# A change to a kernel

A Trainium2 kernel in raw Bass. Each change is traced through the code before it is run; then its result is given, and at the end why.

## The inputs

From the reference program:

~~~python
kernel_name = 'mk_lm_tower_d2_tok_ids256_r4_7c9a2e'
~~~

The reference program's inputs, by name, type and shape:

~~~text
x: int32 [64, 256]
L0_tok_emb_table: float32 [256, 64]
L0_tok_W1: float32 [64, 128]
L0_tok_b1: float32 [64]
L0_tok_W2: float32 [64, 64]
L0_tok_b2: float32 [64]
L0_tok_gamma: float32 [64]
L0_tok_beta: float32 [64]
L0_attn_x_mix: float32 [6, 64]
L0_attn_W_r: float32 [64, 64]
L0_attn_W_k: float32 [64, 64]
L0_attn_W_v: float32 [64, 64]
L0_attn_W_o: float32 [64, 64]
L0_attn_A_w: float32 [64, 64]
L0_attn_B_w: float32 [64, 64]
L0_attn_b_w: float32 [64]
L0_attn_A_a: float32 [64, 64]
L0_attn_B_a: float32 [64, 64]
L0_attn_b_a: float32 [64]
L0_attn_A_g: float32 [64, 128]
L0_attn_B_g: float32 [128, 64]
L0_attn_k_k: float32 [64]
L0_attn_k_a: float32 [64]
L0_attn_r_k: float32 [64]
L0_attn_gn_w: float32 [64]
L0_attn_gn_b: float32 [64]
L0_ffn_gamma: float32 [64]
L0_ffn_beta: float32 [64]
L0_ffn_Wr: float32 [64, 8]
L0_ffn_br: float32 [8]
L0_ffn_W1: float32 [8, 64, 128]
L0_ffn_b1: float32 [8, 128]
L0_ffn_W2: float32 [8, 128, 64]
L0_ffn_b2: float32 [8, 64]
L1_attn_qkv_w: float32 [64, 192]
L1_attn_qkv_b: float32 [192]
L1_attn_proj_w: float32 [64, 64]
L1_attn_proj_b: float32 [64]
L1_ffn_W_gat: float32 [64, 16]
L1_ffn_att_src: float32 [4, 4]
L1_ffn_att_dst: float32 [4, 4]
L1_ffn_b_gat: float32 [16]
L1_ffn_ln_gamma: float32 [16]
L1_ffn_ln_beta: float32 [16]
L1_ffn_W1: float32 [4, 64, 128]
L1_ffn_b1: float32 [4, 128]
L1_ffn_W2: float32 [4, 128, 64]
L1_ffn_b2: float32 [4, 64]
L1_ffn_edge_index: int32 [2, 262144]
~~~

## The kernel

This version passes the check below. Parts that the changes do not touch are left out, as marked.

~~~python
from contextlib import ExitStack
import numpy as np
import concourse.bass as bass
from concourse import mybir
ALU=mybir.AluOpType; ACT=mybir.ActivationFunctionType; AX=mybir.AxisListType
F32=mybir.dt.float32; I32=mybir.dt.int32; U32=mybir.dt.uint32; BF16=mybir.dt.bfloat16
P=128; D=64; M=16384; NT=M//P; EPS=1e-5
HALVES=[(0,slice(0,D)),(1,slice(D,P))]
GI=16
AI=32
T=256; C=64; NC=T//C; LANES=2; ITERS=64//2//LANES
DECAY=-0.6065306597126334
PE_STEPS="xg proj glin zz ss vtok gtk BKt At bon G1 G2 L p2 x2 p4 x4 p8 x8 EE MKV E2 Z0 Z1 W W1T Sp0 O0 U1 Sp1 O1 U2 Sp2 O2 U3 O3 h0 yT wo".split()
ACT_STEPS="xs th za sgt tw ta t1 sq e1 e3 lnk rn V gts BKs Ats bons p2s p4s p8s EEs MKVs E2s Z0s W1Ts S1 S2 S3 Os osq lnv rstd h0s yTs".split()
# ... lines 15 to 21 stand in the diff
CW=64; NCH=RC//CW; NB=3; FPC=2
OOB=float(1<<20)
BIG=1e30
ROW=24
KBIAS=0x20000000
LOC=11; XL=7
NV=2*NT; CA=960; NCA=CA//CW; PA=P*CA; CB=RC-CA
PARTS=((0,64),(64,128))
NORMS=(((0,32),(32,64)),((64,96),(96,128)))
# ... lines 31 to 37 left out
        self.ps=banks; self.pe=pe; self.act=act; self.dve=dve; self.first=first
# ... lines 39 to 49 left out
def sort_plan():
    net=[kind for kind,d,up in network()]+["move"]
    at=0; ready=0.0
    def take(now,most):
        nonlocal at,ready
        n=m=0
        while n<most and at<len(net) and now>=ready:
            now+=2.4; n+=1
            if net[at]=="move": ready=now+20.0; m+=1
            at+=1
        return n,m
# ... lines 61 to 68 left out
def prog(nc, x, embT_d, w1T_d, tb1_d, w2T_d, rows_d, proj_d, wv_d, ag_d, lora_d, bg_d, wo_d, cols_d,
         gam_d, wr_d, br_d, w1_d, b1_d, w2_d, b2_d, qkv_d, proj1_d, wg_d, att_d, lw1_d, lb1_d, lw2_d, lb2_d, fin_d, edges, out):
    with ExitStack() as ctx:
        sb=lambda n,s,d=F32: ctx.enter_context(nc.sbuf_tensor(n,s,d))
        pt=lambda n,s,d=F32: ctx.enter_context(nc.psum_tensor(n,s,d))
        sem=lambda n: ctx.enter_context(nc.semaphore(n))
# ... lines 75 to 78 left out
        H=sb("h_res",[P,NT,D]); ident=sb("ident",[P,P]); ones_f=sb("ones_f",[P,P])
        A0=0; C0=12164; D0=31620; TOTAL=42300; S0=TOTAL-2*RC
        arena=sb("arena",[P,TOTAL])
        def bump(off,end):
            at=[off]
            def take(shape,dt=F32):
                n=int(np.prod(shape)); n=n if dt!=BF16 else (n+1)//2
                v=arena[:,at[0]:at[0]+n]; at[0]+=n
                assert at[0]<=end,(at[0],end)
                if dt!=F32: v=v.bitcast(dt)
                if len(shape)==2: v=v.rearrange("p (a b) -> p a b",b=shape[1])
                if len(shape)==3: v=v.rearrange("p (a b c) -> p a b c",b=shape[1],c=shape[2])
                return v
            take.at=at
            return take
        PS=[pt(f"bank{k}",[P,512]) for k in range(8)]
# ... lines 95 to 115 left out
        s_ld=sem("edges_loaded"); s_const=sem("constants_ready"); s_v=sem("dve_step"); s_key=sem("keys_ready")
        s_sd=sem("sort_block_ready"); s_st=sem("sort_block_stored"); s_sl=sem("sort_block_loaded")
        s_ks=sem("keys_and_pivots_stored"); s_fr=sem("row_edges_loaded"); s_sp=sem("row_steps_ready"); s_sm=sem("row_steps_multiplied"); s_sq=sem("pivots_counted"); s_i2=sem("search_indices_ready"); s_ln=[sem(f"search_rows_gathered_{b}") for b in range(2)]; s_lu=sem("search_rows_used"); s_kr=sem("keys_rearranged"); s_gx=sem("edge_sources_ready")
        s_eps=sem("end_positions_ready"); s_ep=sem("end_positions_stored"); s_epl=sem("start_positions_loaded"); s_zf=sem("zeros_for_terms_ready"); s_zs=sem("terms_zeroed")
        s_gi=sem("scatter_positions_ready"); s_ri=sem("row_indices_ready"); s_ads=sem("dst_terms_scattered"); s_adl=sem("dst_terms_loaded"); s_d0=sem("first_dst_gathered")
        s_gat=[sem(f"gathered_{k}") for k in range(NB)]; s_sum=sem("sums_ready"); s_sst=[sem(f"sums_stored_{k}") for k in range(NB)]
        s_ga=[sem(f"early_gathered_{b}") for b in range(2)]; s_spl=[sem(f"early_spilled_{b}") for b in range(2)]
        s_al=[sem(f"early_loaded_{b}") for b in range(2)]; s_ast=[sem(f"early_sums_stored_{b}") for b in range(2)]; s_am=sem("attn1_constants_set")
        s_xa=sem("exp_arguments_ready"); s_xd=sem("exp_done"); s_ct=sem("carry_ready"); s_cp=sem("carry_transposed"); s_ca=sem("carry_exp_arguments"); s_ce=sem("carry_exp_done")
        s_fg=sem("first_ends_gathered"); s_fw2=sem("first_ends_ready"); s_fs=sem("first_ends_scattered"); s_eg=[sem(f"ends_gathered_{g}") for g in range(NT//32)]
        s_na=sem("node_exp_arguments"); s_ne=sem("node_exp_done")
        TA=PARTS[0][1]
        def spans(*ivs):
            ivs=[list(iv) for iv in ivs]
            def take(shape,dt=F32):
                n=int(np.prod(shape))
                for iv in ivs:
                    if iv[0]+n<=iv[1]:
                        iv[0]+=n
                        return bump(iv[0]-n,iv[0])(shape,dt)
                assert False,(shape,ivs)
# ... lines 137 to 139 left out
        first=bump(AX0,AX0+2*CW*ROW)
# ... lines 141 to 152 left out
        s_tv=sem("table_variance")
# ... lines 154 to 157 left out
        L=[]
        for l in range(LANES):
            B=Lane(PS[4*l:4*l+4],sem(f"pe_step_{l}"),sem(f"act_step_{l}"),sem(f"dve_step_{l}"),1); L.append(B)
            B.ld=sem(f"tokens_loaded_{l}"); B.tk=tks[l]
# ... lines 162 to 171 left out
        s_w=sem("weights_loaded"); s_c=sem("masks_ready");
        s_t=sem("table_matmul"); s_ta=sem("table_act"); s_tt=sem("table_ready"); s_out=sem("out_stored"); s_z=sem("zeros_ready"); s_g=sem("pool_chain")
        col=lambda n: cols[:,COLS.index(n):COLS.index(n)+1]
        STEPS=dict(pe=PE_STEPS,act=ACT_STEPS,dve=DVE_STEPS)
        def mk(eng,me):
            def wait(l,i,*names):
                for e,st,sm in (("pe",PE_STEPS,L[l].pe),("act",ACT_STEPS,L[l].act),("dve",DVE_STEPS,L[l].dve)):
                    at=[st.index(nm.split(":")[1]) for nm in names if nm.split(":")[0]==e]
                    if at: eng.wait_ge(sm,i*len(st)+max(at)+(2 if e=="dve" else 1))
            return wait
        halves=HALVES
        s_mc=sem("layer_masks_and_node_iota_ready")
        con=bump(W0,W2)
# ... lines 185 to 193 stand in the diff
        lst=sb("ln_stat",[P,4,NT])
        s_la=sem("norm_to_act"); s_lb=sem("norm_from_act"); s_lc=sem("norm_log")
        def lanes(pref,n,banks,first=0):
            return [Lane(PS[l*banks:(l+1)*banks],sem(f"{pref}_pe_{l}"),sem(f"{pref}_act_{l}"),sem(f"{pref}_dve_{l}"),first) for l in range(n)]
        big=bump(A0,A0+3072); xTp=[rows_at(A0+3072,(t1-t0)//2,P) for t0,t1 in PARTS]
        take=bump(C0+8192,AX0)
        GC=40; lgs=take([GC,8]); t8=take([GC,8]); q0=take([GC,8]); q1=take([GC,8]); lg2=take([GC,8])
        m1=take([GC]); m2=take([GC]); i1=take([GC]); dd0=take([GC]); w12=take([2,GC]); iom=take([8])
        wfa=take([NT+4,8]); gT=take([5,512])
        FL=[]
        for l in range(2):
            B=Lane(PS[4*l:4*l+4],None,None,None,0); FL.append(B)
            B.hT=big([2,512]); B.acc=take([2,512]); B.tm=(take,big)[l]([2,512])
            B.G=bump(C0+4096*l,C0+4096*l+4096)([2,4,512])
            B.h,B.y,B.bk=(sem(f"ffn0_{n}_{l}") for n in ("hidden","expert_out","turned_back"))
            B.ge,B.mu,B.ad,B.ha=(sem(f"ffn0_{n}_{l}") for n in ("gelu","gated","added","result_added"))
            B.gl=[sem(f"ffn0_gates_loaded_{l}{b}") for b in range(2)]
        s_xn=sem("ffn0_norm_half"); s_xt=sem("ffn0_turned"); s_xs=sem("ffn0_turned_copied"); s_lg=sem("ffn0_logits"); s_gd=sem("ffn0_gate_difference"); s_gt=sem("ffn0_gate_tanh")
        s_gw=sem("ffn0_gates"); s_wt=sem("ffn0_gates_turned"); s_ws=sem("ffn0_gates_copied"); s_gst=[sem(f"ffn0_gates_stored_{c}") for c in range(2)]; NK=NT//8
        AL=lanes("attn1",4,2,first=1); take=bump(C0+8192,AX0)
# ... lines 214 to 222 stand in the diff
            B.xT=take([512]); B.hT=take([2,512]); B.ys=take([2,512])
        s_xst=[sem("xT_stored_0"),sem("xT_stored_1")]; s_tst=[sem("table_stored_0"),sem("table_stored_1")]
        s_xld=[sem("xT_loaded_0"),sem("xT_loaded_1")]; s_yst=[[sem(f"y{q}_stored_{l}") for l in range(2)] for q in range(2)]
        s_fw=sem("layer0_weights_loaded"); s_w2=sem("layer1_weights_loaded")
        def need(eng,B,steps,i,*names,gate=False):
            for e,sm in (("pe",B.pe),("act",B.act),("dve",B.dve)):
                at=[steps[e].index(nm.split(":")[1]) for nm in names if nm.split(":")[0]==e]
                if at: eng.wait_ge(sm,i*len(steps[e])+max(at)+1+(B.first if e=="dve" else 0))
        def ended(eng,L,steps,iters):
            for B in L:
                for e,sm in (("pe",B.pe),("act",B.act),("dve",B.dve)):
                    eng.wait_ge(sm,iters*len(steps[e])+(B.first if e=="dve" else 0))
# ... lines 235 to 246 left out
        s_th=sem("gate_difference_ready"); s_tw=sem("gate_tanh_ready"); s_yl=[sem("y_loaded_0"),sem("y_loaded_1")]; s_yu=sem("y_used"); s_fn=sem("tokens_ready"); s_fv=sem("final_variance"); s_fl=sem("final_log"); s_fr2=sem("final_rstd")
        s_fin=sem("final_rows_loaded")
# ... lines 249 to 253 left out
        x4=xTd.rearrange("(n p) t -> p n t",p=D); y4=yd.rearrange("(n p) (q f) -> p n q f",p=P,q=2)
        @block.sync
        def _(sp):
# ... lines 257 to 265 left out
            sp.dma_start(ad_e.rearrange("(p a b) f -> p a (b f)",p=P,a=16),zfill.unsqueeze(1).broadcast_to((P,16,512))).then_inc(s_zs,16)
            sp.dma_start(tbl.rearrange("(p a b) f -> p a (b f)",p=P,a=8),zfill[:,0:384].unsqueeze(1).broadcast_to((P,8,384))).then_inc(s_zs,16)
            moved=[0]
            def sort_moves(count):
                for _ in range(count):
                    moved[0]+=1; n=moved[0]
                    sp.wait_ge(s_sd,n)
                    if n<=2*XL:
                        k=merge_at((n+1)//2,(n+1)%2)
                        sp.dma_start(sort2,K[k]).then_inc(s_st,16)
                        sp.wait_ge(s_st,16*n)
                        sp.dma_start(K[1-k].rearrange("p (q l) -> p q l",l=16),sortx).then_inc(s_sl,16)
            sort_moves(sum(m for row in REC_AT for _,m in row))
            for l in range(LANES):
                sp.wait_ge(L[l].ld,16*(ITA+1))
                sp.wait_ge(L[l].dve,ITA*len(DVE_STEPS)+1); sp.wait_ge(L[l].pe,ITA*len(PE_STEPS)); sp.wait_ge(L[l].act,ITA*len(ACT_STEPS))
            for dst,src in [(fgam,gam_d),(fwr,wr_d),(fbr,br_d),(fw1,w1_d),(fb1,b1_d),(fw2,w2_d)]:
                sp.dma_start(dst,src).then_inc(s_fw,16)
            with nc.allow_non_contiguous_dma(reason="one bias per partition"):
# ... lines 285 to 291 stand in the diff
            for part,(t0,t1) in enumerate(PARTS):
                k0,k1=t0//8,t1//8; b0,b1=k0//2,k1//2
                if part==0: sort_moves(sum(m for _,m in PRE_AT))
                sp.wait_ge(s_ws,b1)
                for j in range(4): sp.dma_start(gd[j,:,b0:b1,:],gT[32*j:32*j+8,0:b1-b0,:]).then_inc(s_gst[part],16)
                sp.wait_ge(s_xt,k1); sp.wait_ge(s_gst[part],64)
                for k in range(k0,k1):
                    for l,B in enumerate(FL):
                        if k>=2: sp.wait_ge(B.mu,4*(k-1))
                        for h,s in HALVES:
                            sp.dma_start(B.G[s,k%2,:,:],gd[(k%2)*2+l].rearrange("(q a) b t -> a q b t",a=2)[h^l,:,k//2,:].unsqueeze(0).broadcast_to((D,4,512))).then_inc(B.gl[k%2],16)
                    if part==0 and k: sort_moves(sum(m for _,m in FFN_AT[k-1]))
                if part==0:
                    sort_moves(2*XL+1-moved[0])
                    sp.dma_start(keys2,K[0]).then_inc(s_ks,16)
                    sp.dma_start(pvp[1:P,:],pv[0:P-1,:]).then_inc(s_ks,16)
                    sp.dma_start(ep_d[0:1].unsqueeze(0),zrow[:,:]).then_inc(s_ep,16)
                    sp.wait_ge(s_ks,32)
                    with nc.allow_non_contiguous_dma(reason="one word per row"):
                        sp.dma_start(prevk[1:P,0:1],keys_d[0:PA-CA].rearrange("(p c) -> p c",c=CA)[:,CA-1:CA]).then_inc(s_fr,16)
                        sp.dma_start(prevk[:,1:2],keys_d[PA-1:NE-1].rearrange("(p c) -> p c",c=CB)[:,0:1]).then_inc(s_fr,16)
                        sp.dma_start(klast[:,:],keys_d[PA-1:PA].unsqueeze(0).bitcast(I32)).then_inc(s_fr,16)
# ... lines 314 to 327 stand in the diff
                        sp.dma_start(ep_d[1:NV*P+1].rearrange("(t q) -> q t",q=P),endp).then_inc(s_ep,16)
                        sp.wait_ge(s_ep,32)
                        sp.dma_start(startp,ep_d[0:NV*P].rearrange("(t q) -> q t",q=P)).then_inc(s_epl,16)
            def y_load(i):
                for l in range(2):
                    if i: need(sp,YL[l],Y_STEPS,i-1,"pe:h3")
                    sp.dma_start(YL[l].xT[0:D].unsqueeze(1),x4[:,i*2+l:i*2+l+1,:]).then_inc(s_xld[l],16)
# ... lines 335 to 363 left out
            def y_in(i,first):
                for b in range(2):
                    if not first: sp.wait_ge(s_yu,2*i+b-1)
                    sp.dma_start(yb[b],yv[:,bass.ds((i*2+b)*8,8),:]).then_inc(s_yl[b],16)
# ... lines 368 to 371 left out
            sp.dma_start(out.rearrange("(n p) f -> p n f",p=P), H[:,:,:]).then_inc(s_out,16)
            sp.wait_ge(s_out,16)
        @block.gpsimd
        def _(pool):
            G=nc.gpsimd; n=[0]
            def lk(ins):
                n[0]+=1; ins.then_inc(s_g,1); pool.wait_ge(s_g,n[0])
# ... lines 379 to 407 left out
            for r in range(8):
                if r>=2: pool.wait_ge(s_lu,r-1)
                rows=land[r%2].rearrange("p (t w) -> p t w",w=64)
                for u in range(32):
                    t=32*r+u
                    G.indirect_dma_start(out=rows[:,u,:],out_offset=None,in_=keysb,in_offset=bass.IndirectOffsetOnAxis(ap=idx2[:,t:t+1],axis=0)).then_inc(s_ln[r%2],16)
            pool.wait_ge(s_gx,1)
            stored=pool.value_load(glim[0:1,0:1],min_val=16*PARTS[0][1]//8,max_val=16*GI)
            for l in range(2):
                pool.wait_ge(s_tst[l],stored)
# ... lines 418 to 422 left out
            for j in range(NCA):
                if j>=2: pool.wait_ge(s_spl[j%2],16*(j//2))
                for c in range(CW):
                    G.indirect_dma_start(out=early_b[j%2][:,c,:],out_offset=None,in_=tbl,
                        in_offset=bass.IndirectOffsetOnAxis(ap=gidx[:,j*CW+c:j*CW+c+1],axis=0)).then_inc(s_ga[j%2],16)
                    if j and c==CW//4: spill(j-1)
# ... lines 429 to 435 stand in the diff
                            in_=nodeG[:,t,20:24],in_offset=None,bounds_check=NE-1,oob_is_err=False).then_inc(s_ads,16)
            for l in range(2): pool.wait_ge(s_tst[l],16*GI)
            pool.wait_ge(s_ri,1)
            for h in range(2): G.indirect_dma_start(out=dst0[:,h,:],out_offset=None,in_=tbl,in_offset=bass.IndirectOffsetOnAxis(ap=didx[:,h:h+1],axis=0)).then_inc(s_d0,16)
            for j in range(NCH-NCA):
                if j>=NB: pool.wait_ge(s_sst[j%NB],16*(j//NB))
                for c in range(CW):
                    G.indirect_dma_start(out=rch[:,j%NB,c,:],out_offset=None,in_=tbl,
                        in_offset=bass.IndirectOffsetOnAxis(ap=gidx[:,CA+j*CW+c:CA+j*CW+c+1],axis=0)).then_inc(s_gat[j%NB],16)
            for b in range(2): pool.wait_ge(s_ast[b],16*len(range(b,NCA,2)))
            for k in range(NB): pool.wait_ge(s_sst[k],16*len(range(k,NCH-NCA,NB)))
            for h in range(2): G.indirect_dma_start(out=fixr[:,h,:],out_offset=None,in_=sums_d,in_offset=bass.IndirectOffsetOnAxis(ap=fidx[:,h:h+1],axis=0)).then_inc(s_fg,16)
            pool.wait_ge(s_fw2,1)
            for h in range(2): G.indirect_dma_start(out=sums_d,out_offset=bass.IndirectOffsetOnAxis(ap=fidx[:,h:h+1],axis=0),in_=fixr[:,h,:],in_offset=None).then_inc(s_fs,16)
            pool.wait_ge(s_fs,32)
            for t in range(NT):
                for h,at in ((0,ends),(1,ends2)):
                    G.indirect_dma_start(out=at[:,t,:],out_offset=None,in_=sums_d,in_offset=bass.IndirectOffsetOnAxis(ap=eidx[:,h*NT+t:h*NT+t+1],axis=0)).then_inc(s_eg[t//GT],16)
        @block.tensor
        def _(pe):
# ... lines 456 to 466 left out
            def it(i):
                def step(fn):
                    for l in range(LANES):
                        B=L[l]
                        r=fn(l,B,lambda *n: wait(l,i,*n))
                        r.then_inc(B.pe,1)
# ... lines 473 to 508 left out
                def each(o,a,b,l,B):
# ... lines 510 to 555 left out
                def x4(l,B,w):
# ... lines 557 to 647 left out
            for part,(t0,t1) in enumerate(PARTS):
                xn,xTa=xnp[part],xTp[part]; k0,k1=t0//8,t1//8
                if part: recurrence(1)
                half=lambda g: [c for c,(a,b) in enumerate(NORMS[part]) if a<=8*g<b][0]
                def turned(g):
                    pe.wait_ge(s_xn,2*part+half(g)+1)
                    if g>=k0+2: pe.wait_ge(s_xs,g-1)
# ... lines 655 to 667 left out
                pe.wait_ge(s_gw,2*part+2); pe.wait_ge(s_xs,k1)
# ... lines 669 to 676 left out
                def hidden(l,n):
                    B=FL[l]; s=HALVES[l][1]
                    if n>=8*k0+2: pe.wait_ge(B.ge,n-1)
                    mm(B.ps[n%2][:,:],fw1[s,n%8,:],xTa[s,4*(n//8-k0):4*(n//8-k0)+4,:].rearrange("p u t -> p (u t)")).then_inc(B.h,1)
                def expert(l,n):
                    B=FL[l]; e=n%8; k=n//8; q=e//2; m=5*k+(0,1,3,4)[q]
                    if e%2==0:
                        if q<2 and k>k0: pe.wait_ge(B.mu,4*k-1+q)
                        if q==2: pe.wait_ge(B.mu,4*k+2)
                        if q==3: pe.wait_ge(B.ha,k) if k>k0 else pe.wait_ge(B.mu,4*k+1)
                    pe.wait_ge(B.ge,n+1)
                    mm(B.ps[2+m%2][HALVES[(e%2)^l][1],:],fw2[:,e,:],B.hT[:,n%2,:]).then_inc(B.y,1)
                def back(l,k):
                    B=FL[l]; m=5*(k+1)+2
                    pe.wait_ge(B.ad,3*k+3); pe.wait_ge(B.mu,4*k+5 if k+1<k1 else 4*k1)
# ... lines 692 to 702 left out
                for B in FL: pe.wait_ge(B.ha,k1); pe.wait_ge(B.ge,8*k1)
                if part==0:
                    for c in range(32):
                        b=c//2
                        pe.wait_ge(s_sp,c+1)
                        if c%2==0 and b>=8: pe.wait_ge(s_sq,b-7)
                        for u in range(8):
                            k=8*(c%2)+u
                            mm(PS[b%8][:,k*32:(k+1)*32],stp[c%2][:,u*P:(u+1)*P],dph[:,:],True,False)
# ... lines 712 to 718 stand in the diff
                        for B in AL:
                            need(pe,B,A_STEPS,i,*names)
                            fn(B).then_inc(B.pe,1)
                    def xT(B):
                        pe.wait_ge(B.dve,i*len(A_STEPS["dve"])+1)
                        return mm(B.ps[0][0:D,0:P],B.xs,ident[:,:])
                    step(xT,"act:xs")
# ... lines 726 to 737 left out
                    step(PT,"act:ex","dve:sb")
                    def pv(B):
                        for h,s in HALVES:
                            for g in range(4):
                                r=mm(B.ps[0][s,384+g*16:384+(g+1)*16],B.PT[:,g,h*D:(h+1)*D],B.V[:,h,g*16:(g+1)*16])
                        return r
                    step(pv,"act:PTs","dve:vb")
# ... lines 745 to 764 stand in the diff
                    for t in range(4): r=mm(four(B.ps[2+e//2][:,:])[:,t,(e%2)*D:(e%2+1)*D],B.hT[:,e%2,t*P:(t+1)*P],lw2[:,e,:])
                    return r
                for k,e in [("h",0),("h",1),("y",0),("h",2),("y",1),("h",3),("y",2),("y",3)]:
                    for l,B in enumerate(YL):
                        if k=="h":
                            if e==0: pe.wait_ge(s_xld[l],16*i+16)
                            elif l: need(pe,B,Y_STEPS,i,f"act:g{e-1}")
# ... lines 772 to 786 left out
        def _(act):
# ... lines 788 to 800 left out
            def it(i):
                def step(fn,*need):
                    for l in range(LANES):
                        wait(l,i,*need)
                        fn(L[l]).then_inc(L[l].act,1)
                for l in range(LANES):
                    wait(l,i,"dve:oneh")
                    act.dma_start(L[l].tk[:,:],xr[bass.ds((i+1)*LANES+l,1),:].broadcast_to((P,512))).then_inc(L[l].ld,16)
# ... lines 809 to 849 left out
            nl=[0]
            def norm_act(part):
                xn,sq=xnp[part],sqp[part]
                log_and_exp()
                for a,b in NORMS[part]:
                    h=slice(a,b)
                    nl[0]+=1; act.wait_ge(s_la,nl[0])
                    A.activation(sq[:,h,:],xn[:,h,:],ACT.Square).then_inc(s_lb,1)
                    nl[0]+=1; act.wait_ge(s_la,nl[0])
                    A.activation(lst[:,2,h],lst[:,1,h],ACT.Ln,scale=1.0/D,bias=eps[:,0:1]).then_inc(s_lc,1)
                    act.wait_ge(s_lc,nl[0]//2)
                    A.activation(lst[:,3,h],lst[:,2,h],ACT.Exp,scale=-0.5).then_inc(s_lb,1)
            for part,(t0,t1) in enumerate(PARTS):
                xn,xTa=xnp[part],xTp[part]; k0,k1=t0//8,t1//8
# ... lines 864 to 866 left out
                for g in range(k0,k1):
                    act.wait_ge(s_xt,g+1)
                    A.activation(xTa[:,4*(g-k0):4*(g-k0)+4,:].rearrange("p u t -> p (u t)"),PS[g%2][:,:],ACT.Identity,scale=fgam[:,0:1],bias=fgam[:,1:2]).then_inc(s_xs,1)
                for c in range(2):
                    act.wait_ge(s_gd,2*part+c+1)
                    gc=NORMS[part][c][1]-NORMS[part][c][0]
                    A.activation(dd0[:,0:gc],dd0[:,0:gc],ACT.Tanh,scale=0.5).then_inc(s_gt,1)
                for b in range(k0//2,k1//2):
                    act.wait_ge(s_wt,b+1)
                    A.copy(gT[:,b-k0//2,:],PS[(4,5,0,1)[(b-k0//2)%4]][:,:]).then_inc(s_ws,1)
                for n in range(8*k0,8*k1):
                    for B in FL:
                        act.wait_ge(B.h,n+1)
                        if n>=8*k0+2: act.wait_ge(B.y,n-1)
                        A.activation(B.hT[:,n%2,:],B.ps[n%2][:,:],ACT.Gelu,bias=fb1[:,n%8:n%8+1]).then_inc(B.ge,1)
                for B in FL: act.wait_ge(B.ha,k1)
                norm_act(part)
                with act.Fori(t0//4,t1//4) as i:
                    def step(fn,*names):
                        for l,B in enumerate(AL):
                            need(act,B,A_STEPS,i,*names)
                            fn(B,l).then_inc(B.act,1)
                    def xs(B,l):
                        return A.copy(B.xs.unsqueeze(1),xn[:,bass.ds(i*4+l,1),:])
                    step(xs)
                    step(lambda B,l:A.copy(B.xT[0:D],B.ps[0][0:D,0:P]),"pe:xT")
                    def q(B,l):
                        A.copy(B.Q[0:D,0:D],B.ps[0][0:D,P:P+D]); return A.copy(B.Q[D:P,D:P],B.ps[0][D:P,P:P+D])
                    step(q,"pe:qkv")
                    step(lambda B,l:A.activation(B.E,B.E,ACT.Exp,scale=8**-0.5),"dve:sb")
                    step(lambda B,l:A.copy(B.PT.rearrange("p a b -> p (a b)"),B.ps[1][:,:]),"pe:PT")
# ... lines 898 to 921 stand in the diff
                        for B in YL:
                            need(act,B,Y_STEPS,i,f"pe:h{u}")
                            A.activation(B.hT[:,u%2,:],B.ps[u%2][:,:],ACT.Gelu,bias=lb1[:,u:u+1]).then_inc(B.act,1)
                act.wait_ge(s_xa,j+1)
# ... lines 926 to 930 left out
            for g in range(NG):
# ... lines 932 to 934 left out
                A.activation(F.nx,F.nx,ACT.Exp).then_inc(s_ne,1)
                act.wait_ge(s_fv,g+1)
                A.activation(F.st[:,2,:],F.st[:,1,:],ACT.Ln,scale=1.0/16,bias=eps[:,0:1]).then_inc(s_fl,1)
# ... lines 938 to 942 left out
        def _(dve):
            V=nc.vector; n=[0]
            def lk(ins):
                n[0]+=1; ins.then_inc(s_v,1); dve.wait_ge(s_v,n[0])
# ... lines 947 to 961 left out
            V.tensor_scalar(K[0],K[1],sgn[:,0:1],None,ALU.mult).then_inc(s_key,1)
# ... lines 963 to 994 left out
            def norm(dst,k):
                lk(V.tensor_reduce(tst[:,2:4],h0,AX.X,ALU.add))
                lk(V.tensor_scalar(tst[:,2:4],tst[:,2:4],1.0/D,None,ALU.mult))
                lk(V.tensor_tensor(dst,h0,tst[:,2:4].unsqueeze(2).broadcast_to((P,2,D)),ALU.subtract))
                lk(V.tensor_tensor(tm[:,:,:],dst,dst,ALU.mult))
                lk(V.tensor_reduce(tst[:,2:4],tm[:,:,:],AX.X,ALU.add))
                V.tensor_scalar(tst[:,2:4],tst[:,2:4],1.0/D,EPS,ALU.mult,ALU.add).then_inc(s_tv,1)
                dve.wait_ge(s_ta,3+2*k)
                lk(V.tensor_tensor(dst,dst,tst[:,0:2].unsqueeze(2).broadcast_to((P,2,D)),ALU.mult))
# ... lines 1004 to 1015 left out
            def exchange(d,up):
# ... lines 1017 to 1021 left out
                else:
                    x,y=(t.rearrange("p (g u b w d) -> p g u b w d",u=2,b=up//(2*d),w=2,d=d) for t in (x,y))
                    for u in range(2):
                        V.tensor_tensor(y[:,:,u,:,0,:],x[:,:,u,:,0,:],x[:,:,u,:,1,:],ALU.max if u else ALU.min)
                        last=V.tensor_tensor(y[:,:,u,:,1,:],x[:,:,u,:,0,:],x[:,:,u,:,1,:],ALU.min if u else ALU.max)
# ... lines 1027 to 1051 left out
            def it(i):
                def burst(k):
                    if i<ITA: steps_of(REC_AT[i][k])
                def step(fn,*need):
                    for l in range(LANES):
                        wait(l,i,*need)
                        fn(L[l],l).then_inc(L[l].dve,1)
# ... lines 1059 to 1103 left out
            def recurrence(run,each=lambda i: None):
# ... lines 1105 to 1107 left out
                for i in range(i0,i1):
                    it(i); each(i)
                for l in range(LANES):
                    dve.wait_ge(L[l].ld,16*(i1+1))
                    dve.wait_ge(L[l].pe,i1*len(PE_STEPS)); dve.wait_ge(L[l].act,i1*len(ACT_STEPS)); dve.wait_ge(L[l].dve,i1*len(DVE_STEPS)+1)
            recurrence(0)
            lk(V.memset(eps[:,:],EPS))
# ... lines 1115 to 1122 stand in the diff
                    lk(V.tensor_reduce(lst[:,0,h],src[:,h,:],AX.X,ALU.add))
                    V.scalar_tensor_tensor(out=dst[:,h,:],in0=row(0),scalar=-1.0/D,in1=src[:,h,:],op0=ALU.mult,op1=ALU.add).then_inc(s_la,1)
                    nl[0]+=1; nb[0]+=1; dve.wait_ge(s_la,nl[0]); dve.wait_ge(s_lb,nb[0])
                    V.tensor_reduce(lst[:,1,h],sq[:,h,:],AX.X,ALU.add).then_inc(s_la,1)
# ... lines 1127 to 1133 stand in the diff
                dve.wait_ge(s_sm,2*b+2)
                lk(V.tensor_tensor(cnt,v[:,:,1:32],startp[:,ts].unsqueeze(2).broadcast_to((P,16,31)),ALU.is_le))
                lk(V.tensor_reduce(r2[:,ts],cnt,AX.X,ALU.add))
                V.scalar_tensor_tensor(out=r1[:,ts],in0=v[:,:,0],scalar=32.0,in1=r2[:,ts],op0=ALU.mult,op1=ALU.add).then_inc(s_sq,1)
            def pivots():
# ... lines 1139 to 1157 left out
            def keys_apart():
# ... lines 1159 to 1162 left out
                V.tensor_scalar(glim[:,:],glim[:,:],float(16*(GI-PARTS[0][1]//8)),float(16*PARTS[0][1]//8),ALU.mult,ALU.add).then_inc(s_gx,1)
            used=[0]; landed=[0,0]
            def search_round():
                r=used[0]; used[0]+=1; n=32
                landed[r%2]+=16*n; dve.wait_ge(s_ln[r%2],landed[r%2])
                t=n*r; ts=slice(t,t+n); v=land[r%2].rearrange("p (t w) -> p t w",w=64)
                below(t,n,64,v,v,r3)
                lk(V.tensor_scalar(r2[:,ts],r1[:,ts],64.0,None,ALU.mult))
                V.tensor_tensor(endp[:,ts],r2[:,ts],r3[:,ts],ALU.add).then_inc(s_lu,1)
                dve.wait_ge(s_lu,r+1)
                if r==7:
                    lk(V.tensor_scalar(r1[:,:],endp[:,:],-1.0,0.0,ALU.add,ALU.max))
                    V.tensor_copy(eidx[:,:],r1[:,:]).then_inc(s_eps,1)
# ... lines 1176 to 1209 left out
            V.tensor_scalar(iom,iot[:,:],-8.0,None,ALU.add)
            h8=lambda t: t.unsqueeze(2).broadcast_to((P,8,D))
            sc=lambda B: B.ps[1][:,:].rearrange("p (h j) -> p h j",h=8)
            for part,(t0,t1) in enumerate(PARTS):
                xn,xTa=xnp[part],xTp[part]; k0,k1=t0//8,t1//8
# ... lines 1215 to 1221 stand in the diff
                if part==0:
                    V.tensor_copy(i2[0:D],ident[0:D,0:D]); V.tensor_copy(i2[D:P],ident[D:P,D:P])
                    dve.wait_ge(s_fw,16*10)
                for c,(ta,tb) in enumerate(NORMS[part]):
                    gw_=tb-ta; lgs_,t8_,q0_,q1_,lg2_=(t[:,0:gw_,:] for t in (lgs,t8,q0,q1,lg2)); m1_,m2_,i1_,dd_=(t[:,0:gw_] for t in (m1,m2,i1,dd0))
                    g8=lambda t: t.unsqueeze(2).broadcast_to((P,gw_,8)); r8=lambda t: t.unsqueeze(1).broadcast_to((P,gw_,8))
                    dve.wait_ge(s_lg,tb//8)
                    for l in range(2): last=V.tensor_tensor(lgs_.rearrange("p (v l) e -> p v l e",l=2)[:,:,l,:],PS[(2,6)[c]+l][:,0:4*gw_].rearrange("p (t e) -> p t e",e=8),fbr.unsqueeze(1).broadcast_to((P,gw_//2,8)),ALU.add)
# ... lines 1230 to 1238 left out
                    dve.wait_ge(s_gt,2*part+c+1)
# ... lines 1240 to 1249 left out
                for k in range(k0,k1):
                    for q in range(4):
# ... lines 1252 to 1254 left out
                        for l,B in enumerate(FL):
# ... lines 1256 to 1261 left out
                            V.scalar_tensor_tensor(out=B.tm[:,q%2,:] if q else B.acc[:,k%2,:],in0=B.ps[2+m%2][:,:],scalar=fb2[l][:,q:q+1],in1=B.G[:,k%2,q,:],op0=ALU.add,op1=ALU.mult).then_inc(B.mu,1)
                        if q:
                            for l,B in enumerate(FL):
                                dve.wait_ge(B.mu,4*k+q+1)
                                if q>1: dve.wait_ge(B.ad,3*k+q-1)
                                V.tensor_tensor(B.acc[:,k%2,:],B.acc[:,k%2,:],B.tm[:,q%2,:],ALU.add).then_inc(B.ad,1)
                        if part==0: steps_of(FFN_AT[k][q])
                for l in range(2): result(l,k1-1)
                for B in FL: dve.wait_ge(B.ha,k1); dve.wait_ge(B.y,8*k1); dve.wait_ge(B.ge,8*k1)
                if part==0:
                    steps_of((LEFT,0))
                    pivots()
                norm(part,H,xn)
                if part==0: keys_apart()
                if part==0:
# ... lines 1277 to 1285 stand in the diff
                    if part==0: last.then_inc(B.dve,1); dve.wait_ge(B.dve,1)
# ... lines 1287 to 1293 stand in the diff
                            need(dve,B,A_STEPS,i,*names)
                            fn(B,l).then_inc(B.dve,1)
                    step(lambda B,l:V.tensor_tensor(B.K,B.ps[0][:,P+D:2*P].unsqueeze(1).broadcast_to((P,8,D)),h8(hmask),ALU.mult),"act:q")
                    def vb(B,l):
                        v=lambda t: t.rearrange("p (g e d) -> p g e d",g=8,e=2)
                        return V.tensor_tensor(v(B.V.rearrange("p w f -> p (w f)")),v(B.ps[0][:,2*P:3*P]),vmask.unsqueeze(1).unsqueeze(3).broadcast_to((P,8,2,8)),ALU.mult)
                    step(vb,"pe:qkv")
                    step(lambda B,l:V.tensor_reduce(B.mx,sc(B),AX.X,ALU.max),"pe:sc")
                    step(lambda B,l:V.tensor_tensor(B.E,sc(B),h8(B.mx),ALU.subtract),"dve:mx")
                    step(lambda B,l:V.tensor_reduce(B.rs,B.E,AX.X,ALU.add),"act:ex")
                    step(lambda B,l:V.reciprocal(B.rs,B.rs),"dve:sm")
                    step(lambda B,l:V.tensor_tensor(B.o.rearrange("p (h d) -> p h d",h=8),B.ps[0][:,384:448].rearrange("p (h d) -> p h d",h=8),B.rs.unsqueeze(2).broadcast_to((P,8,8)),ALU.mult),"pe:pv","dve:rc")
                    def hh(B,l):
                        v=H[:,bass.ds(i*4+l,1),:]
# ... lines 1308 to 1329 stand in the diff
                V.memset(carry[:,b,0:20],0.0)
                lk(V.memset(carry[:,b,20:24],-BIG))
            for b in range(2): dve.wait_ge(s_spl[b],16*len(range(b,NCA,2)))
            for B in YL: V.memset(B.ys[:,0,0:1],0.0).then_inc(B.dve,1)
            def bias1(i):
                for q in range(2):
                    for l,B in enumerate(YL):
# ... lines 1337 to 1339 left out
                        V.tensor_tensor(v(B.ys[:,q,:]),v(B.ps[2+q][:,:]),b4(lb2[:,2*q:2*q+2,:].rearrange("p a b -> p (a b)")),ALU.add).then_inc(B.dve,1)
            head=lambda f: f//4 if f<16 else f-16
            for n_,(kind,j) in enumerate(STEPS_E):
                for i in FFN1_AT[n_]: bias1(i)
                ea=kind=="early"; c0=j*CW if ea else CA+j*CW; cs=slice(c0,c0+CW)
                R=late_b[j%2] if ea else rch[:,j%NB,:,:]
# ... lines 1346 to 1350 left out
                for f in range(4):
                    last=V.tensor_tensor_scan(adx[:,cs,f],cont[:,cs],adx[:,cs,f],0.0 if j==0 else adx[:,c0-1,f:f+1],ALU.mult,ALU.add)
# ... lines 1353 to 1358 left out
                for f in range(4):
                    last=V.tensor_tensor_scan(mm_[:,1:CW+1,f],neg[:,cs],ee[:,:,f],cin[:,20+f:21+f],ALU.add,ALU.max)
# ... lines 1361 to 1369 left out
                for f in range(20):
                    last=V.tensor_tensor_scan(R[:,:,f],xe[:,0,:,head(f)],R[:,:,f],cin[:,f:f+1],ALU.mult,ALU.add)
# ... lines 1372 to 1374 left out
            for h,cr in enumerate((carry[:,(NCA-1)%2,:],carry[:,2+(NCH-NCA-1)%2,:])):
# ... lines 1376 to 1378 left out
                last=V.tensor_copy(rowx[:,h,2,:],rowk[:,h,6:7].broadcast_to((P,20)))
            last.then_inc(s_ct,1)
# ... lines 1381 to 1403 left out
            for h in range(2):
                for k,t in ((0,fixr[:,h,:]),(1,crow[:,h,0,:])):
                    V.tensor_tensor(f4(t[:,0:16]),f4(t[:,0:16]),w4(h,k),ALU.mult)
                    last=V.tensor_tensor(t[:,16:20],t[:,16:20],fixw[:,h,k,:],ALU.mult)
# ... lines 1408 to 1410 left out
            for g in range(NG):
# ... lines 1412 to 1423 left out
                V.tensor_tensor(F.nx[:,2],esf[:,ts,:],F.den,ALU.subtract).then_inc(s_na,1)
# ... lines 1425 to 1441 left out
                V.tensor_reduce(F.st[:,1,:],F.asq,AX.X,ALU.add).then_inc(s_fv,1)
# ... lines 1443 to 1464 left out
                for u in range(GT//8):
                    k=g*(GT//8)+u; b=k%2
                    dve.wait_ge(s_yl[b],16*(k//2)+16)
                    V.tensor_tensor(ey(yt),ey(yb[b]),F.wf4[:,u*8:u*8+8,:].unsqueeze(3).broadcast_to((P,8,4,D)),ALU.mult).then_inc(s_yu,1)
# ... lines 1469 to 1475 left out
def kernel(**q):
# ... lines 1477 to 1481 left out
    two=lambda w: _np.concatenate([w,w],0)
# ... lines 1483 to 1485 left out
    part=lambda p: {n[len(p):]:v for n,v in a.items() if n.startswith(p)}
    tok,g,f,t,m=part('L0_tok_'),part('L0_attn_'),part('L0_ffn_'),part('L1_attn_'),part('L1_ffn_')
    ins=dict(x=_np.concatenate([a['x'],_np.zeros((4,256),a['x'].dtype)]),embT=tok['emb_table'].T,w1T=tok['W1'][:,:64].T,tb1=c(tok['b1']),w2T=tok['W2'].T,
# ... lines 1489 to 1494 left out
        lw1=m['W1'].transpose(1,0,2),lb1=m['b1'].T,lw2=m['W2'].transpose(1,0,2),lb2=rep(m['b2']),
# ... lines 1496 to 1506 left out
~~~

## The check

Each version is built for the chip and then run in the instruction-level simulator with its race detector on. The run must end, and the outputs must be finite and agree with the reference within bounds. A version can fail by a data race, a semaphore race, a deadlock, NaN or inf, wrong values, a read of memory that it has not written, or a refusal by the build. The simulator fills memory that was never written with NaN and refuses most reads of bytes that still belong to an earlier tile.

## Change 1, to the kernel above

~~~diff
--- before.py
+++ after.py
@@ -15,7 +15,6 @@
 DVE_STEPS="oneh sg w cs ssm kn A R b0 B kp K rk g1 g2 l o d1 d2 d4 d8 bv gb gtb gtw Z1 W U1 U2 U3 mu oc var on og yb h".split()
 COLS="b_w b_a k_k k_a r_k mr mw mk mv ma mg b_w2 b_a2 hk_a nk_a".split()
 A_STEPS=dict(pe="xT qkv sc PT pv oT pj".split(), act="xs xTs q ex PTs oTs".split(), dve="kb vb mx sb sm rc on h".split())
-G_STEPS=dict(pe="xT hg".split(), act="xs xTs hgs".split(), dve="ms rs md rd".split())
 Y_STEPS=dict(pe=["h0","h1","y0","h2","y1","h3","y2","y3"], act=[f"g{e}" for e in range(4)], dve=["b0","b1"])
 NE=262144; EC=NE//P
 RC=EC
@@ -185,9 +184,9 @@
         fgam=con([2]); fwr=con([8]); fbr=con([8]); fw1=con([8,P]); fb1=con([8]); fw2=con([8,D]); fb2=[con([4]),con([4])]; i2=con([D])
         con2=bump(W2,PR0)
         aw=con2([3*D]); ap=con2([D]); hmask=con2([8]); vmask=con2([2])
-        gw=con2([16]); gatt=con2([2,16]); lw1=con2([4,P]); lb1=con2([4]); lw2=con2([4,D]); lb2=con2([4,D])
+        gatt=con2([2,16]); lw1=con2([4,P]); lb1=con2([4]); lw2=con2([4,D]); lb2=con2([4,D])
         iot=sb("iota8",[P,8]); iom4=sb("iota_below_four",[P,4]); iot_i=sb("iota8_i",[P,8],I32); mk_i=sb("mask_iota",[P,2],I32); mkf=sb("mask_iota_f",[P,2])
-        eps=sb("eps",[P,1])
+        eps=sb("eps",[P,1]); gw=sb("graph_weights",[P,ROW])
         rows_at=lambda at,n,w: arena[:,at:at+n*w].rearrange("p (a b) -> p a b",b=w)
         xnp=[rows_at(C0-t0*D,NT,D) for t0,t1 in PARTS]
         sqp=[rows_at(C0+8192-t0*D,NT,D) for t0,t1 in PARTS]
@@ -214,9 +213,8 @@
         for B in AL:
             B.xs=take([D]); B.xT=take([P]); B.Q=take([P]); B.K=take([8,D]); B.V=take([2,D]); B.E=take([8,D])
             B.PT=take([4,P]); B.mx=take([8]); B.rs=take([8]); B.o=take([D]); B.oT=take([P])
-        GL=lanes("gat",2,4,first=1); take=bump(C0+8192,AX0)
-        for B in GL:
-            B.xs=take([4,D]); B.xT=take([512]); B.tm=take([4,16])
+        gxT=bump(C0+12864,AX0)([max(t1-t0 for t0,t1 in PARTS)//4,2*P])
+        s_ghalf=sem("node_norm_half"); s_gturn=sem("node_turned"); s_gcopy=sem("node_turned_copied"); s_gprod=sem("node_products"); s_grow=sem("node_rows_copied")
         xe=PS[5][:,:].rearrange("p (k c f) -> p k c f",k=2,f=4)
         YL=lanes("ffn1",2,4,first=1); YL[1].ps=[PS[4],PS[4],PS[6],PS[7]]; take=bump(E0+NT*ROW,W2)
         for B in YL:
@@ -285,7 +283,7 @@
                 for l in range(2):
                     for h,s in HALVES: sp.dma_start(fb2[l][s],b2_d.rearrange("(q a) d -> a d q",a=2)[h^l]).then_inc(s_fw,16)
             sp.wait_ge(s_zs,32)
-            for dst,src in [(aw[0:D+1],qkv_d),(ap[0:D+1],proj1_d),(gw[0:D],wg_d),(gatt,att_d),(lw1[0:D],lw1_d),(lb1,lb1_d),(lw2,lw2_d),(lb2,lb2_d)]:
+            for dst,src in [(aw[0:D+1],qkv_d),(ap[0:D+1],proj1_d),(gw[0:D,0:16],wg_d),(gw[D:P,0:16],wg_d),(gatt,att_d),(lw1[0:D],lw1_d),(lb1,lb1_d),(lw2,lw2_d),(lb2,lb2_d)]:
                 sp.dma_start(dst,src).then_inc(s_w2,16)
             x4=xTd.rearrange("(n p) t -> p n t",p=D)
             t4=tbl.rearrange("(n p) f -> p n f",p=P)
@@ -314,14 +312,14 @@
                     for c0,c1,p0,n in SPANS:
                         sp.dma_start(K[1][:,c0:c1],keys_d[p0:p0+P*n].rearrange("(p c) -> p c",p=P)).then_inc(s_kr,16)
                 for B in FL: sp.wait_ge(B.ha,k1); sp.wait_ge(B.gl[0],16*k1); sp.wait_ge(B.gl[1],16*k1)
-                with sp.Fori(k0,k1) as i:
-                    for l in range(2):
-                        need(sp,GL[l],G_STEPS,i,"act:xTs")
-                        sp.dma_start(x4[:,bass.ds(i*2+l,1),:],GL[l].xT[0:D].unsqueeze(1)).then_inc(s_xst[l],16)
-                        need(sp,GL[l],G_STEPS,i,"dve:rd")
-                        sp.dma_start(t4[:,bass.ds((i*2+l)*4,4),:],nodeG[:,bass.ds((i*2+l)*4,4),:]).then_inc(s_tst[l],16)
-                ended(sp,GL,G_STEPS,k1)
-                for l in range(2): sp.wait_ge(s_xst[l],16*k1); sp.wait_ge(s_tst[l],16*k1)
+                for b in range(t0//4,t1//4):
+                    sp.wait_ge(s_grow,b+1)
+                    sp.dma_start(t4[:,4*b:4*b+4,:],nodeG[:,4*b:4*b+4,:]).then_inc(s_tst[b%2],16)
+                sp.wait_ge(s_gcopy,t1//4)
+                for b in range(t0//4,t1//4):
+                    for h,s in HALVES:
+                        sp.dma_start(x4[:,b,:].rearrange("d (u a p) -> d u a p",u=2,a=2)[:,:,h,:],gxT[s,b-t0//4,:].rearrange("d (u p) -> d u p",u=2)).then_inc(s_xst[b%2],16)
+                for l in range(2): sp.wait_ge(s_xst[l],32*k1); sp.wait_ge(s_tst[l],16*k1)
                 if part==0:
                     sp.wait_ge(s_eps,1)
                     with nc.allow_non_contiguous_dma(reason="node order"):
@@ -429,7 +427,7 @@
             spill(NCA-1)
             pool.wait_ge(s_gi,1); pool.wait_ge(s_zs,32)
             for t0,t1 in PARTS:
-                ended(pool,GL,G_STEPS,t1//8)
+                pool.wait_ge(s_grow,t1//4)
                 for h in range(2):
                     for t in range(t0,t1):
                         G.indirect_dma_start(out=ad_e,out_offset=bass.IndirectOffsetOnAxis(ap=sidx[:,h*NT+t:h*NT+t+1],axis=0),
@@ -712,7 +710,7 @@
                             r=mm(PS[b%8][:,k*32:(k+1)*32],stp[c%2][:,u*P:(u+1)*P],dpl[:,:],False,True)
                         r.then_inc(s_sm,1)
                     pe.wait_ge(s_sq,16)
-                    pe.wait_ge(s_w2,16*8)
+                    pe.wait_ge(s_w2,16*9)
                 pe.wait_ge(s_am,part+1)
                 with pe.Fori(t0//4,t1//4) as i:
                     def step(fn,*names):
@@ -745,20 +743,22 @@
                     step(lambda B: mm(B.ps[0][0:D,0:P],B.o,ident[:,:]),"dve:on")
                     step(lambda B: mm(B.ps[0][:,448:512],B.oT[0:D+1],ap[0:D+1]),"act:oTs")
                 ended(pe,AL,A_STEPS,t1//4)
-                with pe.Fori(k0,k1) as i:
-                    def step(fn,*names):
-                        for B in GL:
-                            need(pe,B,G_STEPS,i,*names)
-                            fn(B).then_inc(B.pe,1)
-                    def xT(B):
-                        for t in range(4): r=mm(B.ps[0][0:D,t*P:(t+1)*P],B.xs[:,t,:],ident[:,:])
-                        return r
-                    step(xT,"act:xs")
-                    def hg(B):
-                        for t in range(4): r=mm(B.ps[1][:,t*16:(t+1)*16],B.xT[0:D,t*P:(t+1)*P],gw[0:D])
-                        return r
-                    step(hg,"act:xTs")
-                ended(pe,GL,G_STEPS,k1)
+                g0,g1=t0//4,t1//4
+                for b in range(g0,g1+1):
+                    if b<g1:
+                        pe.wait_ge(s_ghalf,2*part+[c for c,(a,z) in enumerate(NORMS[part]) if a<=4*b<z][0]+1)
+                        if b>=g0+4: pe.wait_ge(s_gcopy,b-3)
+                        for u in range(2): r=nc.tensor.transpose(PS[b%4][:,u*P:(u+1)*P],xn[:,4*b+2*u:4*b+2*u+2,:].rearrange("p a d -> p (a d)"),ident[:,:])
+                        r.then_inc(s_gturn,1)
+                    if b>g0:
+                        c=b-1
+                        pe.wait_ge(s_gcopy,c+1)
+                        if c>=g0+2: pe.wait_ge(s_grow,c-1)
+                        for t in range(4):
+                            s=HALVES[t%2][1]
+                            r=mm(PS[4+2*(c%2)+t%2][:,(t//2)*ROW:(t//2+1)*ROW],gxT[s,c-g0,(t//2)*P:(t//2+1)*P],gw[s,:])
+                        r.then_inc(s_gprod,1)
+                pe.wait_ge(s_gcopy,g1); pe.wait_ge(s_grow,g1)
             with pe.Fori(0,GI) as i:
                 def h(e,B): return mm(B.ps[e%2][:,:],lw1[0:D,e,:],B.xT[0:D])
                 def y(e,B):
@@ -898,24 +898,10 @@
                     step(lambda B,l:A.copy(B.oT[0:D],B.ps[0][0:D,0:P]),"pe:oT")
                 ended(act,AL,A_STEPS,t1//4)
                 norm_act(part)
-                def gat(i,first):
-                    def step(fn,*names):
-                        for l,B in enumerate(GL):
-                            need(act,B,G_STEPS,i,*names)
-                            fn(B,l).then_inc(B.act,1)
-                    step(lambda B,l:A.copy(B.xs,xn[:,bass.ds((i*2+l)*4,4),:]))
-                    def xTs(B,l):
-                        if not first: act.wait_ge(s_xst[l],16*i)
-                        return A.copy(B.xT[0:D],B.ps[0][0:D,:])
-                    step(xTs,"pe:xT")
-                    def hgs(B,l):
-                        return A.copy(nodeG[:,bass.ds((i*2+l)*4,4),0:16],B.ps[1][:,0:D].rearrange("p (t f) -> p t f",t=4))
-                    step(hgs,"pe:hg")
-                if part==0: gat(0,True)
-                with act.Fori(k0 or 1,k1) as i:
-                    gat(i,False)
-                ended(act,GL,G_STEPS,k1)
-                for l in range(2): act.wait_ge(s_xst[l],16*k1)
+                for b in range(t0//4,t1//4):
+                    act.wait_ge(s_gturn,b+1)
+                    A.copy(gxT[:,b-t0//4,:],PS[b%4][:,0:2*P]).then_inc(s_gcopy,1)
+                for l in range(2): act.wait_ge(s_xst[l],32*k1)
             for j in range(NCH):
                 for i in FFN1_AT[j]:
                     for u in range(4):
@@ -1115,8 +1101,8 @@
             dve.wait_ge(s_mc,1)
             lk(V.tensor_copy(iot[:,:],iot_i[:,:]))
             lk(V.tensor_scalar(iom4[:,:],iot[:,0:4],-8.0,None,ALU.add))
-            nl=[0]; nb=[0]; nx=[0]
-            def norm(part,src,dst,each=None):
+            nl=[0]; nb=[0]; nx=[0]; ng=[0]
+            def norm(part,src,dst,each=None,seen=None):
                 sq=sqp[part]
                 for a,b in NORMS[part]:
                     h=slice(a,b); row=lambda k: lst[:,k,h].unsqueeze(2).broadcast_to((P,b-a,D))
@@ -1127,7 +1113,7 @@
                     nl[0]+=1; nb[0]+=1; dve.wait_ge(s_lb,nb[0])
                     last=V.tensor_tensor(dst[:,h,:],dst[:,h,:],row(3),ALU.mult)
                     if each is None: lk(last)
-                    else: last.then_inc(each,1); nx[0]+=1; dve.wait_ge(each,nx[0])
+                    else: last.then_inc(each,1); seen[0]+=1; dve.wait_ge(each,seen[0])
             b4=lambda t: t.unsqueeze(1).broadcast_to((P,4)+tuple(t.shape[1:]))
             def pivots_counted(b):
                 ts=slice(16*b,16*b+16); v=PS[b%8][:,:].rearrange("p (t k) -> p t k",k=32)
@@ -1215,7 +1201,7 @@
                 if part: recurrence(1,scatter_positions)
                 norm(part,H,xn)
                 if part==0: steps_of(PRE_AT[0])
-                norm(part,xn,xn,s_xn)
+                norm(part,xn,xn,s_xn,nx)
                 if part==0: steps_of(PRE_AT[1])
                 V.tensor_scalar(iom,iot[:,:],-8.0,None,ALU.add)
                 V.memset(wfa[:,t0:t1+4,:],0.0)
@@ -1277,9 +1263,12 @@
                     lk(V.tensor_scalar(mk_i[:,1:2],mk_i[:,0:1],63,3,ALU.bitwise_and,ALU.logical_shift_right))
                     lk(V.tensor_scalar(mk_i[:,0:1],mk_i[:,0:1],6,None,ALU.logical_shift_right))
                     lk(V.tensor_copy(mkf[:,:],mk_i[:,:]))
-                    dve.wait_ge(s_w2,16*8)
+                    dve.wait_ge(s_w2,16*9)
                     V.tensor_scalar(hmask,iot[:,:],mkf[:,1:2],None,ALU.is_equal)
                     V.tensor_scalar(vmask,iot[:,0:2],mkf[:,0:1],None,ALU.is_equal)
+                    for k in range(2):
+                        lk(V.tensor_tensor(AL[0].K[:,0,0:16],gw[:,0:16],gatt[:,k,:],ALU.mult))
+                        lk(V.tensor_reduce(gw[:,16+4*k:20+4*k],AL[0].K[:,0,0:16].rearrange("p (g e) -> p g e",g=4),AX.X,ALU.add))
                 for B in AL:
                     V.memset(B.xT[D:D+1],1.0); V.memset(B.oT[D:D+1],1.0)
                     V.memset(B.Q[0:D,D:P],0.0); last=V.memset(B.Q[D:P,0:D],0.0)
@@ -1287,7 +1276,7 @@
                 V.memset(eps[:,:],EPS).then_inc(s_am,1)
                 dve.wait_ge(s_am,part+1)
                 for i in range(t0//4,t1//4):
-                    if part==0 and i in (4,6,9,11,13,15): search_round()
+                    if part==0 and i in (2,4,6,8,10,12,14): search_round()
                     if part: row_edges(i-t0//4)
                     def step(fn,*names):
                         for l,B in enumerate(AL):
@@ -1308,22 +1297,15 @@
                         return V.tensor_tensor(v,v,B.ps[0][:,448:512].unsqueeze(1),ALU.add)
                     step(hh,"pe:pj")
                 ended(dve,AL,A_STEPS,t1//4)
+                norm(part,H,xn,s_ghalf,ng)
                 if part==0:
                     while used[0]<8: search_round()
-                norm(part,H,xn)
-                if part==0:
-                    for B in GL: V.memset(B.tm,0.0).then_inc(B.dve,1)
-                with dve.Fori(k0,k1) as i:
-                    def step(fn,*names):
-                        for l,B in enumerate(GL):
-                            need(dve,B,G_STEPS,i,*names)
-                            if not names[1:]: dve.wait_ge(B.dve,i*len(G_STEPS["dve"])+1)
-                            fn(B,l).then_inc(B.dve,1)
-                    for k,(m,r_) in enumerate((("hgs","ms"),("hgs","md"))):
-                        step(lambda B,l:V.tensor_tensor(B.tm,nodeG[:,bass.ds((i*2+l)*4,4),0:16],b4(gatt[:,k,:]),ALU.mult),"act:hgs",*(["dve:rs"] if k else []))
-                        step(lambda B,l:V.tensor_reduce(nodeG[:,bass.ds((i*2+l)*4,4),16+4*k:20+4*k],B.tm.rearrange("p t (g e) -> p t g e",g=4),AX.X,ALU.add),f"dve:{r_}")
-                ended(dve,GL,G_STEPS,k1)
-                for l in range(2): dve.wait_ge(s_xst[l],16*k1)
+                for b in range(t0//4,t1//4):
+                    dve.wait_ge(s_gprod,b+1)
+                    for a in range(2): last=V.tensor_copy(nodeG[:,4*b:4*b+4,:].rearrange("p (u a) f -> p u a f",a=2)[:,:,a,:],PS[4+2*(b%2)+a][:,0:2*ROW].rearrange("p (u f) -> p u f",u=2))
+                    last.then_inc(s_grow,1)
+                dve.wait_ge(s_grow,t1//4)
+                for l in range(2): dve.wait_ge(s_xst[l],32*k1)
             lk(V.tensor_tensor(esf,nodeG[:,:,16:20],nodeG[:,:,20:24],ALU.add))
             lk(V.scalar_tensor_tensor(out=esf,in0=esf,scalar=0.2,in1=esf,op0=ALU.mult,op1=ALU.max))
             for b in (1,3):
~~~

### Trace

1. Hunks in order.
 - `G_STEPS` is removed.
 - `gw` leaves `con2` and becomes an own tensor `graph_weights` [P,24]; `gatt` to `lb2` move down 16 words.
 - `GL` is replaced by `gxT` [16,256] at C0+12864 and by `s_ghalf`, `s_gturn`, `s_gcopy`, `s_gprod`, `s_grow`.
 - Sync: `wg_d` is loaded twice, a ninth `s_w2` DMA; the stores of `t4` and `x4` become unrolled loops over blocks b.
 - Pool: its wait becomes `s_grow`.
 - Tensor: `s_w2` 16*9; a pipeline of transposes and products in banks 0-3 and 4-7.
 - Scalar: copies PS[b%4] to `gxT`.
 - Vector: `norm` takes `seen`; folded weights go to gw[:,16:24]; search rounds move; PSUM is copied into `nodeG`.

2. Space of `gxT`. One `AL` lane takes 64+128+128+512+128+512+512+8+8+64+128=2192 words, four take 8768, so `AL` ends at C0+16960 under the same limit `AX0`. `gxT` is max(64)//4=16 by 256 = 4096 words, C0+12864 to C0+16960. It fits. `sqp` ends at C0+12288 and `xnp` covers C0 to C0+4096, so neither is touched. The new tensor adds 96 bytes per partition, a small growth.

3. Does `gxT` overwrite live `AL` data? Scalar writes it after `ended(act,AL,...)`, which waits for all three engines of the lanes, and after `norm_act`. Before part 1 reuses the bytes, Vector waits `s_grow` and `s_xst` 32*k1, Scalar waits `s_xst`, Sync waits both stores and `s_gcopy`, and Tensor waits `s_gcopy` and `s_grow`. Products read `gxT` before `s_gprod`, hence before `s_grow`. Closed for these four engines.

4. Could the pool's late gathers land in `gxT` while `x4` is still being stored? They wait `s_tst` 16*GI, not `s_xst`. The address of `rch` and `dst0` is in lines left out, and `gxT` stays inside the region `AL` already owned. Printed lines show no overlap; this remains a small open risk. `early_b` may run during part 1's attention and so must lie outside `AL`, as must `land`, which search rounds read inside the attention loop.

5. Folded weights. `gw[0:D,0:16]` and `gw[D:P,0:16]` are both loaded, so all 128 partitions hold data; Vector waits `s_w2` 144 = 9 DMAs. For k=0,1 the product goes into `AL[0].K[:,0,0:16]`, then the reduce over e writes columns 16-19 and 20-23. Each goes through `lk`, so the read-after-write on one engine has its semaphore. Scratch K at C0+8512 lies in `sq` and old gate bytes; `norm(part,H,xn)` has finished its Scalar exchange by then, and the later `kb` is ordered by `lk`. Tensor reads gw after `s_am`, incremented after these waits. The result x·(W·a) equals the old (x·W)·a up to rounding.

6. Half-norm signals. `norm(part,H,xn,s_ghalf,ng)` increments once per half: 1,2 in part 0, 3,4 in part 1. Tensor waits 2*part+c+1: b=0 waits 1, b=8 waits 2, b=16 waits 3, b=31 waits 4. `nx` keeps its own count for `s_xn`. Correct.

7. Transposes. b=0 turns tiles 0,1 into bank 0 columns 0-127 and tiles 2,3 into 128-255; partition half is a, column half is u. The operands are fp32 [128,128], contiguous in `xn`; PSUM is the legal target. At b=4 the wait is `s_gcopy`>=1, so bank 0 has been copied; at b=20 it is 17, bank 0 of b=16. b=16..19 meet banks emptied by `ended`. Scalar waits `s_gturn` b+1, which sits on the last transpose. No bank is shared by two engines at once.

8. Products. For c=0, t=0,2 use partitions 0-63 and bank 4, t=1,3 use 64-127 and bank 5. The Trainium skill (PSUM) warns against different row tiles writing one bank; here each row half has its own bank. Two starts in one bank clear flags, but columns 0-23 and 24-47 are disjoint and each sum is a single matmul, so nothing is lost. c=2 waits `s_grow`>=1, freeing banks 4,5; c=31 waits 30. The last trip b=g1 makes only product g1-1. Closed.

9. Copy-out. Vector's a=0 copy takes bank 4+2(b%2), a=1 the next, [P,2,24] into rows 4b+2u+a. Product t lands at bank t%2, column (t//2)*24, tile t=2u+a: the indices agree, and all 24 columns of each row are written. `s_grow` is on the second copy; the skill's PSUM page states that Vector's queue is strict FIFO.

10. Stores. `t4` per b waits `s_grow` b+1; eight DMAs per parity give 128 in part 0, 256 at the end, matching `stored` and 16*GI. `x4`: two DMAs per b, so 8*2*16=256=32*8 per parity, then 512. The waits ask for the full total of part 0's stores or of both parts', and Sync waits for part 0's total before it issues part 1's stores, so partial DMA increments cannot satisfy them. The view (u a p) with index h takes tile 2u+h from `gxT` half h, order (u p): right.

11. Deadlock? Vector's norm needs only Scalar. Scalar then copies what Tensor turned; Tensor blocks at b=g0+1 on `s_gcopy` and proceeds as Scalar arrives. Tensor's c=2 waits for Vector, which may still be in the last search round; that round needs only pool gathers, which wait `s_lu`. Seven rounds run at i=2..14 and the `while` runs the eighth. Sync reaches `s_eps` afterwards, and that increment came from round 7. No cycle. Pool's `s_grow` 16 and 32 cover its `nodeG` reads.

12. Other removed waits: Scalar no longer waits for Vector's end, but its next printed work depends on Vector or Tensor steps issued after their `s_grow` waits. `xn` is overwritten by gate loads only after Sync's `s_gcopy`, which implies the transposes finished.

13. Forecast: every printed count and layout agrees. The riskiest new access is the paired row-half products, closed by `PS[4+2*(c%2)+t%2]` together with `pe.wait_ge(s_grow,c-1)`. What remains is a race of the late gathers with the `x4` stores if hidden buffers shared `gxT`. A pass is the likelier result.

Verdict before the run: it passes the check (chance of passing: 80 in 100).

### Result

The version passed the check.

## Why change 1 passed

A near version failed with a data race:

~~~text
PsumBankConflict: PSUM bank conflict (core 0): PE WRITE(bank4) and the earlier PE WRITE(bank4) both use PSUM bank 4, partitions 0-31, and nothing orders them: the earlier instruction is PE instruction #6984 and engine PE is only synchronized with PE instructions through #6979. PSUM collision: two Tensor Engine matmuls from different row tiles (stationary operands at SBUF partitions 0 and 64, tiling mode 64x128) write the same PSUM bank quadrant (partitions 0-127 and 0-127) without ordering. The PE array runs different row tiles of one tiling mode concurrently; on trn2 this is NRT error 1004 (PSUM_COLLISION) at 4 or more fp32 columns per matmul and silently wrong sums at 1-2 columns.
[cut]
~~~

From that version to this one (the hunks that bear on the fault; 3 others are left out):

~~~diff
--- before.py
+++ after.py
@@ -215,5 +215,5 @@
             B.PT=take([4,P]); B.mx=take([8]); B.rs=take([8]); B.o=take([D]); B.oT=take([P])
         gxT=bump(C0+12864,AX0)([max(t1-t0 for t0,t1 in PARTS)//4,2*P])
-        s_gn=sem("node_norm_half"); s_gt=sem("node_turned"); s_gx=sem("node_turned_copied"); s_gh=sem("node_products"); s_gr=sem("node_rows_copied")
+        s_ghalf=sem("node_norm_half"); s_gturn=sem("node_turned"); s_gcopy=sem("node_turned_copied"); s_gprod=sem("node_products"); s_grow=sem("node_rows_copied")
         xe=PS[5][:,:].rearrange("p (k c f) -> p k c f",k=2,f=4)
         YL=lanes("ffn1",2,4,first=1); YL[1].ps=[PS[4],PS[4],PS[6],PS[7]]; take=bump(E0+NT*ROW,W2)
@@ -747,17 +747,17 @@
                 for b in range(g0,g1+1):
                     if b<g1:
-                        pe.wait_ge(s_gn,2*part+[c for c,(a,z) in enumerate(NORMS[part]) if a<=4*b<z][0]+1)
-                        if b>=g0+4: pe.wait_ge(s_gx,b-3)
+                        pe.wait_ge(s_ghalf,2*part+[c for c,(a,z) in enumerate(NORMS[part]) if a<=4*b<z][0]+1)
+                        if b>=g0+4: pe.wait_ge(s_gcopy,b-3)
                         for u in range(2): r=nc.tensor.transpose(PS[b%4][:,u*P:(u+1)*P],xn[:,4*b+2*u:4*b+2*u+2,:].rearrange("p a d -> p (a d)"),ident[:,:])
-                        r.then_inc(s_gt,1)
+                        r.then_inc(s_gturn,1)
                     if b>g0:
                         c=b-1
-                        pe.wait_ge(s_gx,c+1)
-                        if c>=g0+4: pe.wait_ge(s_gr,c-3)
+                        pe.wait_ge(s_gcopy,c+1)
+                        if c>=g0+2: pe.wait_ge(s_grow,c-1)
                         for t in range(4):
                             s=HALVES[t%2][1]
-                            r=mm(PS[4+c%4][:,t*ROW:(t+1)*ROW],gxT[s,c-g0,(t//2)*P:(t//2+1)*P],gw[s,:])
-                        r.then_inc(s_gh,1)
-                pe.wait_ge(s_gx,g1); pe.wait_ge(s_gr,g1)
+                            r=mm(PS[4+2*(c%2)+t%2][:,(t//2)*ROW:(t//2+1)*ROW],gxT[s,c-g0,(t//2)*P:(t//2+1)*P],gw[s,:])
+                        r.then_inc(s_gprod,1)
+                pe.wait_ge(s_gcopy,g1); pe.wait_ge(s_grow,g1)
             with pe.Fori(0,GI) as i:
                 def h(e,B): return mm(B.ps[e%2][:,:],lw1[0:D,e,:],B.xT[0:D])
@@ -1298,11 +1298,12 @@
                     step(hh,"pe:pj")
                 ended(dve,AL,A_STEPS,t1//4)
-                norm(part,H,xn,s_gn,ng)
+                norm(part,H,xn,s_ghalf,ng)
                 if part==0:
                     while used[0]<8: search_round()
                 for b in range(t0//4,t1//4):
-                    dve.wait_ge(s_gh,b+1)
-                    V.tensor_copy(nodeG[:,4*b:4*b+4,:],PS[4+b%4][:,0:4*ROW].rearrange("p (t f) -> p t f",t=4)).then_inc(s_gr,1)
-                dve.wait_ge(s_gr,t1//4)
+                    dve.wait_ge(s_gprod,b+1)
+                    for a in range(2): last=V.tensor_copy(nodeG[:,4*b:4*b+4,:].rearrange("p (u a) f -> p u a f",a=2)[:,:,a,:],PS[4+2*(b%2)+a][:,0:2*ROW].rearrange("p (u f) -> p u f",u=2))
+                    last.then_inc(s_grow,1)
+                dve.wait_ge(s_grow,t1//4)
                 for l in range(2): dve.wait_ge(s_xst[l],32*k1)
             lk(V.tensor_tensor(esf,nodeG[:,:,16:20],nodeG[:,:,20:24],ALU.add))
~~~

The easiest place to break is the pair of products that read the two partition halves of `gxT`. With `s=HALVES[t%2][1]`, products t=0,2 take stationary operands from partitions 0-63 and t=1,3 from 64-127: two row tiles. The message and the PSUM skill page both give the rule: on trn2, different row tiles of one tiling mode must not write one bank quadrant unordered.

The near version wrote all four into `PS[4+c%4][:,t*ROW:(t+1)*ROW]`. Its message reports exactly that, bank 4 with stationary operands at partitions 0 and 64. Likely the pair is two neighbouring products of one block.

Here `PS[4+2*(c%2)+t%2]` gives each half its own bank: 4 and 6 for the lower half, 5 and 7 for the upper. A bank returns after two blocks, so the wait becomes `if c>=g0+2: pe.wait_ge(s_grow,c-1)`: c=2 waits for 1, c=31 for 30. Vector copies both banks and increments `s_grow` on the second copy.

The near version also bound `s_gt` and `s_gx`, names already held by "ffn0_gate_tanh" and "edge_sources_ready". One semaphore would then have served two purposes (not run separately). The names `s_gturn` and `s_gcopy` avoid that.

The trace in hindsight. The forecast was right. Step 8 decided it: it applied the row-tile rule and found a separate bank per half, and step 9 matched the copies to the banks. The recounts agree: 2192 words per `AL` lane, 8768 for four, `gxT` ending at C0+16960, 256 per parity on `s_xst` in part 0.

Step 4 left open whether `rch` or `dst0` shares bytes with `gxT`; its remark that `early_b` and `land` must lie outside `AL` is an inference over left-out lines. The pass settles that doubt for the simulator's race detector only. The trace never tested whether the new semaphore names were already in use; in the printed lines they are not.

To carry over. When small matmuls are split over partition halves 0-63 and 64-127, check that products of one tiling mode from different row halves do not write the same PSUM bank quadrant without ordering and that each bank's reuse wait fits the new bank cycle. Also check that new semaphore variables do not rebind names still in use.
